# A change to a kernel

A Trainium2 kernel in raw Bass. Each change is traced through the code before it is run; then its result is given, and at the end why.

## The inputs

From the reference program:

~~~python
kernel_name = 'mk_gnn_preln_d2_gnn_r8_d3d61d'
~~~

The reference program's inputs, by name, type and shape:

~~~text
x: float32 [1250, 1024]
src: int32 [20000]
dst: int32 [20000]
edge_weight: float32 [20000]
L0_gnn_wenc: float32 [500, 1024]
L0_gnn_benc: float32 [500]
L0_gnn_wdec: float32 [1024, 500]
L0_gnn_bdec: float32 [1024]
L0_gnn_conv_weight: float32 [500, 500]
L0_gnn_lin_weight: float32 [500, 500]
L1_gnn_W: float32 [1024, 1024]
L1_gnn_b: float32 [1024]
~~~

## The kernel

This version passes the check below. Parts that the changes do not touch are left out, as marked.

~~~python
from contextlib import ExitStack
import concourse.bass as bass
from concourse import mybir
ALU = mybir.AluOpType
ACT = mybir.ActivationFunctionType
AX = mybir.AxisListType.X
F32 = mybir.dt.float32
F32R = mybir.dt.float32r
F16 = mybir.dt.float16
BF16 = mybir.dt.bfloat16
I32 = mybir.dt.int32
N = 1250
E = 20000
DIM = 1024
EMB = 500
PB = 125
NB = 10
FB = 4
KB = 8
NG = 5
GN = 250
# ... lines 22 to 29 left out
HW = NWIN // 2 + 1
# ... lines 31 to 38 left out
NXN = 6
# ... lines 40 to 44 left out
RA = R1 + 13120
A_SLOT = 10016
RC = RA + NG * A_SLOT
RH = RC + 25024
H_SLOT = 8000
RW = RH + NG * H_SLOT
# ... lines 51 to 53 left out
RX = RN + 4064
# ... lines 55 to 64 left out
class Signal:
    def __init__(self, sem, events, by=1):
# ... lines 67 to 69 left out
        self.values = {e: (i + 1) * by for i, e in enumerate(self.events)}
        self.n = 0
    def at(self, *event):
        return self.sem, self.values[event]
    def up(self, *event):
        assert self.events[self.n] == event, (self.events[self.n], event)
        self.n += 1
        return self.sem, self.by
# ... lines 78 to 81 left out
    def up(self):
        self.n += 1
        return self.sem, 1
    def now(self):
        return self.sem, self.n
def f32(ap):
    return ap.bitcast(F32)
def build(nc, x, src, dst, ew, dst_s, sd_rows, w_rows, wenc, benc, conv, lin, wdec, W, b, out):
# ... lines 90 to 92 left out
    def signal(name, events, by=1):
        return Signal(sem(name), events, by)
    def at(name, offset, shape, dt):
        return nc.alloc_sbuf_tensor_at(name, shape, dt, offset=SBUF0 + offset)
    small_at = [0]
    def small(name, shape, dt, width):
# ... lines 99 to 103 left out
        assert small_at[0] <= R1, small_at
# ... lines 105 to 117 left out
    col = {name: small(name, [128, NB], F32, 4) for name in
           ("ve", "sq", "ry", "rt", "rt2", "rstd", "nb", "sc2", "nb2", "degx", "deg", "dinv", "dsc", "dr",
            "va", "vx", "vb")}
    dq = small("dq", [128, NB, 3], F16, 2)
    edge_k = at("edge_k", R1, [128, 2, 2 * HW], BF16)
    edge_w = at("edge_w", R1 + 1024, [128, HW, 3, GB], BF16)
    iota_s = at("iota_s", R1 + 2560, [128, 128, GB], BF16)
    iota_m = iota_s[:, 0:KEYS, :]
    s_hot, m_hot = [], []
    for i, o in enumerate((R1 + 5088, RA + 4 * A_SLOT, RN + 4 * 4096)):
# ... lines 128 to 141 stand in the diff
    zlo = [at(f"zlo_{i}", RZ + i * Z_SLOT, [128, KB, GN], F32R) for i in range(2)]
    zhi = [at(f"zhi_{i}", RZ + i * Z_SLOT + 8000, [128, KB, GN], F32R) for i in range(2)]
    xn = [at(f"xn_{i}", RN + i * 4096 if i < 4 else RA + 3 * A_SLOT + (i - 4) * 4096, [128, DIM], F32) for i in range(NXN)]
    ra1 = RA + A_SLOT
    junk = at("junk", ra1, [128, 5, 500], BF16)
    wide = at("wide", RH + 4 * H_SLOT, [128, 2, DIM], BF16)
    d5 = at("d5", ra1 + 5024, [128, 500], I32)
    d16 = at("d16", ra1 + 7040, [128, 500], F16)
    o = ra1 + A_SLOT
# ... lines 151 to 153 left out
    assert 3072 + 6 * 1024 <= A_SLOT and 8192 <= A_SLOT
    o = RA
# ... lines 156 to 158 left out
    dinv_row = at("dinv_row", R1 + 8000, [128, N], F32)
    vjunk = at("vjunk", RX + 2 * A_SLOT, [128, N], BF16)
    assert RX + 2 * A_SLOT + 2500 <= REND
    cv32 = at("cv32", RN, [128, FB, EMB], F32)
    cvlo = at("cvlo", RN, [128, FB, EMB], F32R)
    cvhi = at("cvhi", RN + 8000, [128, FB, EMB], F32R)
    ln32 = at("ln32", RZ + Z_SLOT, [128, FB, EMB], F32)
    lnlo = at("lnlo", RZ + Z_SLOT, [128, FB, EMB], F32R)
    lnhi = at("lnhi", RZ + Z_SLOT + 8000, [128, FB, EMB], F32R)
# ... lines 168 to 178 stand in the diff
    bb = at("bb", RB, [128, DIM], F32)
    t32o = [RB + 4096, RB + 6144, R1 + 8192, R1 + 10240]
    t32 = [at(f"t32_{i}", t32o[i], [128, 512], F32) for i in range(4)]
    U_all = at("U_all", RH, [128, NG, KB, GN], F32)
    U_lo = at("U_lo", RH, [128, NG, KB, GN], F32R)
    U32, Ulo = ([a[:, u] for u in range(NG)] for a in (U_all, U_lo))
    RQ = RFREE + 3 * UNIT
# ... lines 186 to 196 left out
    Shi = [at(f"Shi_{i}", o, [128, 4, PB], F32R) for i, o in enumerate([RB + 2 * UNIT, RB + 3 * UNIT] + late[:4])]
    x1b = at("x1b", RG, [128, NB, DIM], F32)
    assert late[6] + UNIT <= RH and RB + 4 * UNIT <= REND
# ... lines 200 to 209 left out
    clt = [at(f"clt_{i}", o, [128, NB, PB], F16) for i, o in enumerate(
        (RFREE, RFREE + 2528, RH + 4 * H_SLOT, RH + 4 * H_SLOT + 2528))]
    assert RFREE + 2 * 2528 <= RC
    ps_all = ctx.enter_context(nc.psum_tensor("ps", [128, 8, 512], F32))
    ps = [ps_all[:, i, :] for i in range(8)]
    rows_d = nc.dram_tensor("rows_scratch", (2, N), F32).ap()
    dinv_d = nc.dram_tensor("dinv_scratch", (1, N), F32).ap()
    x1_d = nc.dram_tensor("x1_scratch", (NB, PB, DIM), F32).ap()
    c_d = nc.dram_tensor("c_scratch", (NT + 1, N), F16)
    clo_d = nc.dram_tensor("clo_scratch", (NB, PB, NB * PB), F16).ap()
    SLOTS = [("enc", g, f) for g in range(NG) for f in range(FB)] + [("conv", k) for k in range(NB)]
    NE = NG * FB
    SPLIT = 4 * GN // WD // BATCH
# ... lines 223 to 232 left out
    assert [i for h in hots for i in h] == list(range(NBATCH))
# ... lines 234 to 236 left out
        return range(i * BATCH, min(NWIN, (i + 1) * BATCH))
    WD_AT = ((0, 1), (2,), (3,), ())
    PAIRS = ((0, 1), (2, 3), (4,))
    SEQ = [("u", p, k) for p in range(len(PAIRS)) for k in range(KB)] + [("w", u, m) for u in range(NG) for m in ORDER]
    bank8 = {item: (2 + n) % 8 for n, item in enumerate(SEQ)}
    before8 = {item: SEQ[n - 8] if n >= 8 else None for n, item in enumerate(SEQ)}
    def turn_bank(k, h):
# ... lines 244 to 249 stand in the diff
        return [(i,) for i in range(n)]
    GF = [(g, f) for g in range(NG) for f in range(FB)]
    KC = [(k, c) for k in range(NB) for c in range(2)]
    d_d5 = signal("d_d5", [()], 16)
    d_xn = [signal(f"d_xn{i}", [(k,) for k in range(i, NB, NXN)], 16) for i in range(NXN)]
    d_we = [signal(f"d_we{f}", [()], 16) for f in range(FB)]
    d_be = signal("d_be", [()], 16)
# ... lines 257 to 260 left out
    d_drow = signal("d_drow", [()], 16)
    d_wd = signal("d_wd", [()], 16)
    d_c = signal("d_c", one(NB + 1), 16)
# ... lines 264 to 267 left out
    d_out = signal("d_out", [(u, half, c, i) for u in range(NG) for m, half, c in FINAL if (u, m) != (NG - 1, ORDER[-1])
# ... lines 269 to 279 left out
    norm_of = [n for n, (c0, c1) in enumerate(NORMS) for _ in range(c0, c1)]
# ... lines 281 to 291 left out
    enc_done = signal("enc_done", GF)
    hhi_ok = signal("hhi_ok", GF)
    hlo_ok = signal("hlo_ok", GF)
# ... lines 295 to 304 left out
    cvhi_ok = signal("cvhi_ok", one(2))
    cvlo_ok = signal("cvlo_ok", one(2))
    lnhi_ok = signal("lnhi_ok", [()])
    lnlo_ok = signal("lnlo_ok", [()])
    conv_done = signal("conv_done", one(NB))
    h2hi_ok = signal("h2hi_ok", one(NB))
    h2lo_ok = signal("h2lo_ok", one(NB))
# ... lines 312 to 322 stand in the diff
    sq_ok = signal("sq_ok", [()])
    dinv_ok = signal("dinv_ok", [()])
    va_ok = signal("va_ok", one(NB))
    wdhi_ok = signal("wdhi_ok", one(FB))
    wdlo_ok = signal("wdlo_ok", one(FB))
    dec_done = signal("dec_done", KC)
    x1_ok = signal("x1_ok", KC)
# ... lines 330 to 333 left out
    t32_ok = signal("t32_ok", KC)
# ... lines 335 to 342 left out
    W_SEQ = [e[1:] for e in SEQ if e[0] == "w"]
    S_ok = signal("S_ok", [(u, m) for u in range(NG) for m in (5, 2, 1, 6, 7)])
# ... lines 345 to 360 left out
    g_take = signal("g_take", [(k, what) for k in range(NB) for what in ("lo", "turn0", "turn1")])
# ... lines 362 to 365 left out
    clt_used = signal("clt_used", [("v", k) for k in range(NB)] + [("u", u) for u in range(NG)])
    vs, As, gs = Steps(sem("vector_step")), Steps(sem("scalar_step")), Steps(sem("general_step"))
    def sync(q):
# ... lines 369 to 393 left out
        with q.If(general > 0):
# ... lines 395 to 397 left out
            for i, (dest, s_ap) in enumerate(((ge_i[0:PB, 0, :], src), (ge_i[0:PB, 1, :], dst), (ge_w[0:PB, :], ew))):
# ... lines 399 to 404 left out
        q.dma_start(dinv_d[0].rearrange("(k p) -> p k", p=PB), col["dinv"][0:PB, :],
                    allow_slow_non_contiguous=True).then_inc(*d_dinv.up())
        q.wait_ge(*win_done.at(NWIN - 1))
        q.wait_ge(*settled.at())
        q.wait_ge(*d_dinv.at())
        q.dma_start(dinv_row[0:PB, :], dinv_d.to_broadcast([PB, N])).then_inc(*d_drow.up())
        for k in range(NB):
            q.wait_ge(*diagC.at(k))
            q.dma_start(c_d.ap()[k * PB:(k + 1) * PB, :], C[0:PB, k, :]).then_inc(*d_c.up(k))
# ... lines 414 to 420 stand in the diff
        q.wait_ge(*va_ok.at(NB - 1))
        q.wait_ge(*d_c.at(NB))
        for d in range(NB):
            q.dma_start(CT[:, d, :], bass.AP(tensor=c_d, offset=d * PB, ap=[[N, NT], [1, 128]]), transpose=True
                        ).then_inc(*d_ct.up(d))
        def load_clt(i, *event):
            q.dma_start(clt[i][0:PB].rearrange("p a c -> p (a c)"), clo_d[event[-1] * 2 + i % 2 if event[0] == "u" else event[-1]]
# ... lines 428 to 441 left out
        with q.If(general > 0):
            for u in range(NG):
# ... lines 444 to 450 left out
        for u in range(NG):
            for m, half, c in FINAL:
                k, cs = 2 * u + half, slice(512 * c, 512 * c + 512)
# ... lines 454 to 456 left out
                for i, (r0, r1) in enumerate(((0, 120), (120, PB))):
                    q.dma_start(out[k * PB + r0:k * PB + r1, cs], x1b[r0:r1, k, cs]).then_inc(*d_out.up(u, half, c, i))
        k = 2 * (NG - 1)
# ... lines 460 to 463 left out
        q.wait_ge(*d_out.at(NG - 1, 1, 0, 1))
# ... lines 465 to 467 left out
    def gpsimd(p):
# ... lines 469 to 474 left out
        for g in range(NG - 1):
            p.memset(f32(hhi[g][:, 0, :]), 1.0).then_inc(*one_row.up(g))
# ... lines 477 to 501 left out
        p.memset(f32(ouhi[0][:, 0, :]), 1.0).then_inc(*one_row0.up())
        p.wait_ge(*A_put.at(NU - 1))
        p.wait_ge(*made_v.at("loops"))
        for k in range(NB):
            d_ap = C[0:PB, k, k * PB:(k + 1) * PB]
            p.tensor_tensor(d_ap, d_ap, loops[0:PB, 0:PB], ALU.add).then_inc(*diagC.up(k))
        for k in range(NB - 1):
            for c in range(2):
                p.wait_ge(*t32_ok.at(k, c))
                cs = slice(512 * c, 512 * c + 512)
                p.tensor_tensor(glo[k][0:PB, cs], t32[(2 * k + c) % 4][0:PB, :], ghi[k][0:PB, cs], ALU.subtract
# ... lines 513 to 515 left out
        def row_sum(u, m):
            one_of, other, op = {5: ((0, 0), (0, 1), ALU.add), 2: ((1, 0), (1, 1), ALU.add), 1: ((0, 0), (1, 1), ALU.add),
                                 6: ((1, 0), (0, 0), ALU.subtract), 7: ((0, 1), (1, 1), ALU.subtract)}[m]
# ... lines 519 to 521 left out
        def row_lo(u, m):
            i = {3: 0, 4: 1}.get(m)
            of = S32[m][:, :, :] if i is None else quarter(u, i, i)
            o_ap = Slo[m][:, :, :] if i is None else Ulo[u][:, 4 * i:4 * i + 4, i * PB:i * PB + PB]
            p.wait_ge(*Shi_ok.at(u, m))
            p.tensor_tensor(o_ap, of, f32(Shi[W_SEQ.index((u, m)) % 6][:, :, :]), ALU.subtract).then_inc(*Slo_ok.up(u, m))
        p.wait_ge(*Blo_ok.at(3))
        p.wait_ge(*bias_ok.at(NB - 1))
        for u in range(NG):
# ... lines 531 to 547 left out
    def scalar(a):
# ... lines 549 to 558 left out
        def block_mean(k):
            a.wait_ge(*d_xn[k % NXN].at(k))
            a.activation(wide[0:PB, 0], xn[k % NXN][0:PB, :], ACT.Copy, scale=1.0 / DIM,
# ... lines 562 to 566 left out
        def wenc_hi(f):
            a.wait_ge(*d_we[f].at())
            a.activation(wehi[f][:, :, :], we32[f][:, :, :], ACT.Copy).then_inc(*whi_a.up(f))
        def z_relu(k, h):
            kw = dict(scale=col["rstd"][0:PB, k:k + 1], bias=col["nb"][0:PB, k:k + 1])
            part = xn[k % NXN][0:PB, 512 * h:512 * h + 512]
            a.wait_ge(*norm_ok.at(norm_of[k]))
            a.activation(part, part, ACT.Relu, **kw).then_inc(*relu_a.up(k, h))
# ... lines 575 to 582 left out
        def enc_sigmoid(s):
# ... lines 584 to 587 left out
            a.activation(h32[g][0:PB, f, :], ps[s % 3][0:PB, 0:GN], ACT.Sigmoid, bias=benc_t[0:PB, f:f + 1])
            if f == 0 and g < NG - 1:
                a.wait_ge(*one_row.at(g))
            a.activation(hhi[g][0:PB, f, :], ps[s % 3][0:PB, 0:GN], ACT.Sigmoid, bias=benc_t[0:PB, f:f + 1]
                         ).then_inc(*hhi_ok.up(g, f))
        def adj_evac(u):
            bank = 3 + u % 3
            v = ps[bank][0:PB, 0:500].rearrange("p (w x l a) -> p x a w l", w=WD, x=2, l=WD, a=NB)
            g, d0 = divmod(u * 25, GN)
            a.wait_ge(*win_done.at(u * WD + WD - 1))
            a.activation(C[0:PB, :, u * 25:u * 25 + 25].rearrange("p a (w l) -> p a w l", w=WD), v[:, 0], ACT.Copy)
            a.activation(A32[g][0:PB, :, d0:d0 + 25].rearrange("p a (w l) -> p a w l", w=WD), v[:, 1], ACT.Copy
                         ).then_inc(*A_put.up(u))
        def conv_evac_hi(k):
            a.wait_ge(*conv_done.at(k))
            a.activation(h2hi[0:PB, k, :], ps[(NE + k) % 3][0:PB, 0:EMB], ACT.Copy).then_inc(*h2hi_ok.up(k))
# ... lines 604 to 614 left out
        for s, slot in enumerate(SLOTS):
# ... lines 616 to 640 left out
            if s == 5:
                a.wait_ge(*key_turn.at(0))
                a.activation(edge_k[:, :, :].rearrange("p k (t w) -> p (k t) w", t=2),
                             ps[3][:, :].bitcast(BF16)[:, 0:512].rearrange("p (k w) -> p k w", w=128)[:, :, 0:HW], ACT.Copy
# ... lines 645 to 657 left out
            if s in (17, 18):
                js = slice(2 * s - 34, 2 * s - 32)
                a.wait_ge(*d_cv.at())
                a.activation(cvhi[:, js, :], cv32[:, js, :], ACT.Copy).then_inc(*cvhi_ok.up(s - 17))
            if s == 19:
                a.wait_ge(*d_lin.at())
                a.activation(lnhi[:, :, :], ln32[:, :, :], ACT.Copy).then_inc(*lnhi_ok.up())
            if slot[0] == "conv":
                conv_evac_hi(slot[1])
        def split_A(g, s0):
            if (g, s0) == (0, 0):
# ... lines 669 to 682 stand in the diff
                a.wait_ge(*deg_a.at(k - 2))
            a.activation(vjunk[0:PB, :], C[0:PB, k, :], ACT.Copy, accum_out=col["deg"][0:PB, k:k + 1]
# ... lines 685 to 704 stand in the diff
            a.wait_ge(*ve_ok.at(k))
            a.activation(col["sq"][0:PB, k:k + 1], col["ve"][0:PB, k:k + 1], ACT.Sqrt).then_inc(*sqk_ok.up(k))
        def norm2_apply(k):
            kw = dict(scale=col["sc2"][0:PB, k:k + 1], bias=col["nb2"][0:PB, k:k + 1])
            a.wait_ge(*nb2_ok.at(k))
            a.activation(ghi[k][0:PB, :], x1[0:PB, k, :], ACT.Relu, **kw).then_inc(*ghi_ok.up(k))
            for c in range(2):
# ... lines 712 to 720 left out
        def u_evac(p, k):
            us = PAIRS[p]
            a.wait_ge(*u_done.at(p, k))
            a.activation(U_all[:, us[0]:us[-1] + 1, k, :],
                         ps[bank8["u", p, k]][:, 0:len(us) * GN].rearrange("p (g n) -> p g n", n=GN), ACT.Copy
                         ).then_inc(*u_put.up(p, k))
        def W_hi(m):
# ... lines 728 to 734 left out
            a.activation(Bhi[m][:, :, :], B32[B_OF[m]][:, :, :], ACT.Copy).then_inc(*Bhi_ok.up(m))
        def row_hi(u, m):
# ... lines 737 to 746 left out
            a.activation(Shi[n % 6][:, :, :], of, ACT.Copy).then_inc(*Shi_ok.up(u, m))
# ... lines 748 to 763 left out
        for n, (u, m) in enumerate(W_SEQ):
            if n >= 4:
                row_hi(u, m)
        k = 2 * (NG - 1)
        for i in range(2):
            cs = slice(256 * i, 256 * i + 256)
            a.wait_ge(*half_ok.at(i))
            a.dma_start(out[k * PB + 120:(k + 1) * PB, cs], x1b[120:PB, k, cs]).then_inc(*d_side.up(i))
    def vector(v):
        v.memset(onesf[:, :], 1.0).then_inc(*made_v.up("ones"))
        v.memset(col["degx"][:, :], 0.0)
        v.memset(col["vx"][:, :], 0.0).then_inc(*vs.up())
        zeros = vs.now()
        v.wait_ge(*made_p.at("thr"))
        v.tensor_scalar(thr_half[:, :], thr[:, :], 0.5, None, ALU.subtract).then_inc(*made_v.up("thr_half"))
# ... lines 779 to 789 left out
        def find_windows(t):
            v.wait_ge(*counted.at(t))
            v.tensor_scalar(cnt[0:HW, t:t + 1], cnt[0:HW, t:t + 1], 0.5, NSAMP / 2 - 1.0, ALU.mult, ALU.add).then_inc(*vs.up())
            v.wait_ge(*vs.now())
            v.tensor_scalar(row_i[0:HW, t:t + 1], cnt[0:HW, t:t + 1], 0.0, None, ALU.max).then_inc(*row_ok.up(t))
        def with_eps(c0, c1, scale=1.0):
            return v.tensor_scalar(col["ve"][0:PB, c0:c1], mv[0:PB, c0:c1, 1], scale, EPS, ALU.mult, ALU.add)
        def norm_step(n):
            c0, c1 = NORMS[n]
            cs = slice(c0, c1)
            var, d = col["ve"][0:PB, cs], col["rstd"][0:PB, cs]
            y, t, t2 = (col[name][0:PB, cs] for name in ("ry", "rt", "rt2"))
# ... lines 802 to 805 left out
            elif c0 < 6:
                with_eps(c0, c0 + 1).then_inc(*vs.up())
                with_eps(c0 + 1, c1, 1.0 / DIM).then_inc(*vs.up())
            else:
                with_eps(c0, c1, 1.0 / DIM).then_inc(*vs.up())
            v.wait_ge(*vs.now())
            v.tensor_scalar(y.bitcast(I32), var.bitcast(I32), -0.5, float(0x5F3759DF), ALU.mult, ALU.add).then_inc(*vs.up())
            for new in (y, y, d):
                v.wait_ge(*vs.now())
                v.tensor_tensor(t, y, y, ALU.mult).then_inc(*vs.up())
                v.wait_ge(*vs.now())
                v.scalar_tensor_tensor(t2, t, -0.5, var, ALU.mult, ALU.mult).then_inc(*vs.up())
# ... lines 818 to 821 left out
            v.scalar_tensor_tensor(col["nb"][0:PB, cs], mv[0:PB, cs, 0], -1.0, d, ALU.mult, ALU.mult).then_inc(*norm_ok.up(n))
        def z_lo(k):
            g, i = divmod(k, 2)
            for h in range(2):
                o_ap = zlo[g % 2][:, 4 * h:4 * h + 4, i * PB:i * PB + PB]
# ... lines 827 to 830 left out
        def wenc_lo(f):
            v.wait_ge(*(whi_a if f else whi_p).at(f))
            v.tensor_tensor(welo[f][:, :, :], we32[f][:, :, :], f32(wehi[f][:, :, :]), ALU.subtract).then_inc(*wlo_ok.up(f))
# ... lines 834 to 863 left out
        def edge_keys():
            src_i = sdw[0:HW, :, 0, :]
            K = [k[0:HW] for k in kf]
            v.wait_ge(*d_gat[0].at())
            v.wait_ge(*d_gat[2].at())
            v.tensor_scalar(K[1], src_i, 1.0 / PB, -0.496, ALU.mult, ALU.add).then_inc(*vs.up())
# ... lines 870 to 872 left out
            v.tensor_scalar(K[3], K[1], MAGIC, None, ALU.add).then_inc(*vs.up())
# ... lines 874 to 877 left out
            v.tensor_scalar(K[1], K[3], MAGIC, None, ALU.subtract).then_inc(*vs.up())
            v.wait_ge(*vs.now())
            v.scalar_tensor_tensor(kb[0:HW, 0], K[1], -float(PB), K[0], ALU.mult, ALU.add).then_inc(*key_ok.up("s"))
            v.tensor_tensor(K[4], K[1], K[2], ALU.add).then_inc(*vs.up())
            v.wait_ge(*vs.now())
            v.tensor_copy(kb[0:HW, 1], K[4]).then_inc(*key_ok.up("key"))
            v.tensor_scalar(K[3], K[4], 0.0, None, ALU.is_ge).then_inc(*vs.up())
            v.wait_ge(*vs.now())
            v.scalar_tensor_tensor(K[5], K[4], float(KEYS), K[3], ALU.is_lt, ALU.mult).then_inc(*vs.up())
            v.wait_ge(*vs.now())
            v.tensor_reduce(got[0:HW, :], K[5].rearrange("p a e -> p (a e)"), AX, ALU.add).then_inc(*key_ok.up("got"))
        def edge_weights():
            K = [k[0:HW] for k in kf]
# ... lines 891 to 894 left out
            v.tensor_tensor(K[0], ww[0:HW], kb[0:HW, 2], ALU.subtract).then_inc(*vs.up())
            v.wait_ge(*vs.now())
            v.tensor_copy(kb[0:HW, 3], K[0]).then_inc(*vs.up())
            v.wait_ge(*vs.now())
            v.tensor_tensor(K[2], K[0], kb[0:HW, 3], ALU.subtract).then_inc(*vs.up())
            v.wait_ge(*vs.now())
            v.tensor_copy(kb[0:HW, 4], K[2]).then_inc(*key_ok.up("w"))
# ... lines 902 to 916 left out
        for s, slot in enumerate(SLOTS):
# ... lines 918 to 943 left out
            if s in (18, 19):
                js = slice(2 * s - 36, 2 * s - 34)
                v.wait_ge(*cvhi_ok.at(s - 18))
                v.tensor_tensor(cvlo[:, js, :], cv32[:, js, :], f32(cvhi[:, js, :]), ALU.subtract).then_inc(*cvlo_ok.up(s - 18))
# ... lines 948 to 951 left out
            if s == NE:
                v.wait_ge(*lnhi_ok.at())
                v.tensor_tensor(lnlo[:, :, :], ln32[:, :, :], f32(lnhi[:, :, :]), ALU.subtract).then_inc(*lnlo_ok.up())
# ... lines 955 to 961 left out
        with v.If(general > 0):
# ... lines 963 to 970 left out
            v.memset(loops[0:PB, :], 0.0).then_inc(*gs.up())
            v.wait_ge(*gs.now())
            v.tensor_copy(ge_f[0:PB, 0:2, :], ge_i[0:PB]).then_inc(*gs.up())
            for j in range(3):
                v.wait_ge(*gs.now())
                v.tensor_copy(ge_b[0:PB, :], ge_w[0:PB, :]).then_inc(*gs.up())
                v.wait_ge(*gs.now())
                v.tensor_copy(ge_f[0:PB, 2 + j, :], ge_b[0:PB, :]).then_inc(*gs.up())
                v.wait_ge(*gs.now())
                v.tensor_tensor(ge_w[0:PB, :], ge_w[0:PB, :], ge_f[0:PB, 2 + j, :], ALU.subtract).then_inc(*gs.up())
            v.wait_ge(*gs.now())
            lo = g_clo[0:PB].rearrange("p a c -> p (a c)")
            for k in range(NB):
                with v.Fori(0, CH) as i:
# ... lines 985 to 990 left out
                    for j in range(3):
                        ins = v.tensor_scalar(go_d[0:PB, 1 + j, :], gi_d[0:PB, :], d, ge_f[0:PB, 2 + j, bass.ds(i, 1)],
                                              ALU.is_equal, ALU.mult)
# ... lines 994 to 997 left out
                for g in range(NG):
                    bk, c0 = divmod(g * GN, 500)
                    v.tensor_copy(A32[g][0:PB, k, :], ps[3 + bk][0:PB, c0:c0 + GN])
                for bk, c0, c1 in BANKS:
                    v.tensor_copy(C[0:PB, k, c0:c1], ps[bk][0:PB, 0:c1 - c0]).then_inc(*gs.up())
                    v.wait_ge(*gs.now())
                    ins = v.tensor_tensor(lo[:, c0:c1], ps[bk][0:PB, 0:c1 - c0], C[0:PB, k, c0:c1], ALU.subtract)
                ins.then_inc(*g_take.up(k, "lo"))
                v.wait_ge(*g_take.at(k, "lo"))
                v.wait_ge(*zeros)
                v.tensor_reduce(col["degx"][0:PB, k:k + 1], lo, AX, ALU.add).then_inc(*gs.up())
# ... lines 1009 to 1015 left out
            v.wait_ge(*g_take.at(NB - 1, "turn1"))
            v.wait_ge(*gs.now())
            v.memset(got[:, :], 0.0).then_inc(*settled.up())
        h2lo_ok.n = h2lo_ok.values[NB - 2,] - 1
        settled.n = 0
        with v.Else():
            v.memset(got[:, :], 0.0).then_inc(*settled.up())
# ... lines 1023 to 1058 stand in the diff
                v.tensor_tensor(deg, col["deg"][0:PB, :], col["degx"][0:PB, :], ALU.add).then_inc(*dr_ok.up())
                v.wait_ge(*sq_ok.at())
                v.reciprocal(y, col["sq"][0:PB, :]).then_inc(*vs.up())
                v.wait_ge(*vs.now())
                v.tensor_tensor(t, y, y, ALU.mult).then_inc(*vs.up())
                v.wait_ge(*vs.now())
                v.tensor_tensor(t2, t, deg, ALU.mult).then_inc(*vs.up())
                v.wait_ge(*vs.now())
                v.tensor_scalar(t, t2, -0.5, 1.5, ALU.mult, ALU.add).then_inc(*vs.up())
                v.wait_ge(*vs.now())
                v.tensor_tensor(col["dinv"][0:PB, :], t, y, ALU.mult).then_inc(*dinv_ok.up())
                v.wait_ge(*dinv_ok.at())
                v.tensor_scalar(col["dsc"][0:PB, :], col["dinv"][0:PB, :], 1.0 / GSCALE, None, ALU.mult).then_inc(*vs.up())
        dsc_ready = vs.now()
        with v.If(general > 0):
            v.memset(ps[7][0:PB, 0:32], 0.0).then_inc(*gs.up())
            v.tensor_scalar(col["dr"][0:PB, :], col["dinv"][0:PB, :], GSCALE, None, ALU.mult).then_inc(*gs.up())
            for j in range(3):
                v.wait_ge(*gs.now())
                ins = v.tensor_copy(dq[0:PB, :, j], col["dr"][0:PB, :])
                if j < 2:
                    ins.then_inc(*gs.up())
                    v.wait_ge(*gs.now())
                    v.tensor_tensor(col["dr"][0:PB, :], col["dr"][0:PB, :], dq[0:PB, :, j], ALU.subtract).then_inc(*gs.up())
# ... lines 1083 to 1085 left out
            v.tensor_reduce(col["dr"][0:PB, :], ps[7][0:PB, 0:30].rearrange("p (k j) -> p k j", j=3), AX, ALU.add
                            ).then_inc(*gs.up())
            v.wait_ge(*gs.now())
            v.tensor_scalar(col["vx"][0:PB, :], col["dr"][0:PB, :], 1.0 / GSCALE, None, ALU.mult).then_inc(*gs.up())
            v.wait_ge(*gs.now())
        v.wait_ge(*va_ok.at(NB - 1))
        v.tensor_tensor(col["vx"][0:PB, :], col["va"][0:PB, :], col["vx"][0:PB, :], ALU.add).then_inc(*vs.up())
        v.wait_ge(*vs.now())
        v.tensor_tensor(col["vb"][0:PB, :], col["vx"][0:PB, :], col["dinv"][0:PB, :], ALU.mult).then_inc(*vs.up())
        vb_ready = vs.now()
        def residual(k, c):
# ... lines 1097 to 1099 left out
            v.tensor_tensor(r, r, ps[dec_bank(k, c)][0:PB, 0:512], ALU.add).then_inc(*x1_ok.up(k, c))
        def norm2_stats(k, c):
            v.wait_ge(*x1_ok.at(k, c))
            return v.bn_stats(stats[0:PB, k, c, :], x1[0:PB, k, 512 * c:512 * c + 512])
        def norm2_step(k, n):
            ks = slice(k, k + 1)
            y, t, t2, var, r, s2 = (col[name][0:PB, ks] for name in ("ry", "rt", "rt2", "ve", "rstd", "sc2"))
            if n == 0:
                v.wait_ge(*sqk_ok.at(k))
                v.reciprocal(y, col["sq"][0:PB, ks]).then_inc(*vs.up())
            else:
                v.wait_ge(*step_done[0])
            if n == 1:
                v.tensor_tensor(t, y, y, ALU.mult).then_inc(*vs.up())
            if n == 2:
                v.tensor_tensor(t2, t, var, ALU.mult).then_inc(*vs.up())
            if n == 3:
                v.tensor_scalar(t, t2, -0.5, 1.5, ALU.mult, ALU.add).then_inc(*vs.up())
            if n == 4:
                v.tensor_tensor(r, t, y, ALU.mult).then_inc(*vs.up())
            if n == 5:
                v.tensor_scalar(s2, r, col["dinv"][0:PB, ks], GSCALE, ALU.mult, ALU.mult).then_inc(*vs.up())
            if n == 6:
                v.scalar_tensor_tensor(col["nb2"][0:PB, ks], mv[0:PB, k, 0:1], -1.0, s2, ALU.mult, ALU.mult
# ... lines 1124 to 1148 left out
        for c in range(2):
            cs = slice(512 * c, 512 * c + 512)
            v.wait_ge(*t32_ok.at(k, c))
            v.tensor_tensor(glo[k][0:PB, cs], t32[(2 * k + c) % 4][0:PB, :], ghi[k][0:PB, cs], ALU.subtract
# ... lines 1153 to 1156 left out
        for k in range(NB):
            v.wait_ge(*(glo_p.at(k, 1) if k < NB - 1 else glo_v.at(k, 1)))
            v.scalar_tensor_tensor(x1[0:PB, k, :], bb[0:PB, :], col["vb"][0:PB, k:k + 1], x1[0:PB, k, :], ALU.mult, ALU.add
                                   ).then_inc(*bias_ok.up(k))
        v.tensor_scalar(col["dr"][0:PB, :], col["dsc"][0:PB, :], -1.0, None, ALU.mult).then_inc(*vs.up())
# ... lines 1162 to 1164 left out
        def W_lo(m):
            v.wait_ge(*Bhi_ok.at(m))
            v.tensor_tensor(Blo[m][:, :, :], B32[B_OF[m]][:, :, :], f32(Bhi[m][:, :, :]), ALU.subtract
# ... lines 1168 to 1170 left out
        W_sum(1, "S1", "B11", "B22", ALU.add)
# ... lines 1172 to 1198 left out
        for i, done in enumerate((half_done.at(), w_done.at(*LAST))):
            r = x1b[0:PB, k, 256 * i:256 * i + 256]
            v.wait_ge(*done)
            v.scalar_tensor_tensor(r, ps[(bank8[("w", *LAST)] + i) % 8][0:PB, 256 * i:256 * i + 256], col["dsc"][0:PB, k:k + 1], r,
                                   ALU.mult, ALU.add).then_inc(*half_ok.up(i))
    def tensor(t):
        def mm(o_ap, lhsT, rhs, start, stop):
            return t.matmul(o_ap, lhsT, rhs, start=start, stop=stop)
# ... lines 1207 to 1232 left out
        def enc(s, ws):
            g, f = SLOTS[s][1:]
            i = g % 2
            o_ap = slot_bank(s)[0:PB, 0:GN]
# ... lines 1237 to 1258 left out
        def first_hi(f):
            o_ap = slot_bank(f)[0:PB, 0:GN]
            t.wait_ge(*(whi_a if f else whi_p).at(f))
            for k in range(KB):
                mm(o_ap, wehi[f][:, k, :], zhi[0][:, k, :], k == 0, False)
                mm(o_ap, wehi[f][:, k, :], zlo[0][:, k, :], False, False)
        def first_lo(f):
            t.wait_ge(*wlo_ok.at(f))
            for k in range(KB):
                ins = mm(ps[f % 3][0:PB, 0:GN], welo[f][:, k, :], zhi[0][:, k, :], False, k == KB - 1)
            ins.then_inc(*enc_done.up(0, f))
        def conv_block(s, ws):
# ... lines 1271 to 1273 left out
            o_ap = slot_bank(s)[0:PB, 0:EMB]
            if k == 0:
                t.wait_ge(*cvhi_ok.at(1))
            for j in range(FB):
                L, H = hlo[g][0:PB, j, n0:n0 + PB], hhi[g][0:PB, j, n0:n0 + PB]
                if i == 0:
                    t.wait_ge(*hhi_ok.at(g, j))
                mm(o_ap, H, cvhi[0:PB, j, :], j == 0, False)
                if (k, j) == (0, 0):
                    t.wait_ge(*cvlo_ok.at(1))
                mm(o_ap, H, cvlo[0:PB, j, :], False, False)
                if i == 0:
                    t.wait_ge(*hlo_ok.at(g, j))
                ins = mm(o_ap, L, cvhi[0:PB, j, :], False, j == FB - 1)
# ... lines 1288 to 1292 left out
        def adj_window(w):
# ... lines 1294 to 1301 left out
            S, bank = s_hot[r][:, q, :, g], ps[3 + u % 3]
            o_a = bank[:, 100 * pos + KEYS:100 * pos + 100]
            mm(bank[:, 100 * pos:100 * pos + 100], S, m_hot[r][:, q, 0:2, :, g], True, False)
# ... lines 1305 to 1308 left out
        for r in range(5):
            ins = mm(ps[r][0:HW, 0:500], identh[0:5, r:r + 1].to_broadcast([5, HW]), d16[0:5, :], True, True)
        ins.then_inc(*spread.up())
        for _ in range(WARM):
            mm(ps[7][:, 0:128], identh[:, :], identh[:, :], True, True)
# ... lines 1314 to 1316 left out
        for s, slot in enumerate(SLOTS):
# ... lines 1318 to 1329 left out
            if s == 5:
                for n, (bank, kinds) in enumerate(((3, (0, 1)), (4, (2, 3, 4)))):
                    view = ps[bank][:, :].bitcast(BF16)
# ... lines 1333 to 1335 left out
                    for m, kind in enumerate(kinds):
# ... lines 1337 to 1340 left out
                mm(ps[5][0:1, 0:1], got[0:HW, 0:1], onesf[0:HW, 0:1], True, True).then_inc(*got_sum.up())
        t.wait_ge(*flag_ok.at())
        general = t.value_load(flag[0:1, 0:1])
        def count_again():
# ... lines 1345 to 1348 left out
            for k in range(NB):
                if k:
                    t.wait_ge(*g_take.at(k - 1, "turn1"))
                for bk, c0, c1 in BANKS:
                    for half in range(2):
                        mm(ps[bk + 3 * half][0:PB, 0:c1 - c0], gz[0:PB, 0:PB], gz[0:PB, 0:c1 - c0], True, False)
                bk, c0 = divmod(k * PB, 500)
                mm(ps[bk][0:PB, c0:c0 + PB], identb[0:PB, 0:PB], identb[0:PB, 0:PB], False, False).then_inc(g_empty, 1)
                with t.Fori(0, CH):
                    t.wait_ge(g_full, 1)
                    t.sem_clear(g_full)
                    for bk, c0, c1 in BANKS:
                        mm(ps[bk][0:PB, 0:c1 - c0], go_s[0:PB, 0:PB], go_d[0:PB, 0, c0:c1], False, False)
                        for j in range(3):
                            ins = mm(ps[3 + bk][0:PB, 0:c1 - c0], go_s[0:PB, 0:PB], go_d[0:PB, 1 + j, c0:c1], False, False)
                    ins.then_inc(g_empty, 1)
                for bk, c0, c1 in BANKS:
                    for half in range(2):
                        ins = mm(ps[bk + 3 * half][0:PB, 0:c1 - c0], gz[0:PB, 0:PB], gz[0:PB, 0:c1 - c0], False, True)
                ins.then_inc(*g_sums.up(k, "sum"))
                t.wait_ge(*g_take.at(k, "lo"))
                for half in range(2):
                    view = ps[6 + half][0:PB, :].bitcast(F16).rearrange("p (j c) -> p j c", c=128)[:, :, 0:PB]
# ... lines 1372 to 1377 stand in the diff
                t.wait_ge(*oulo_ok.at(*GF[n - 6]))
            elif n < 3:
# ... lines 1380 to 1409 stand in the diff
                    agg_edges(g, fo)
        def degrees_extra():
            t.wait_ge(*g_dq.at())
            for k in range(NB):
                i = k % 2
                t.wait_ge(*clt_in[i].at("v", k))
                for d in range(NB):
                    ins = mm(ps[7][0:PB, 3 * k:3 * k + 3], clt[i][0:PB, d, :], dq[0:PB, d, :], d == 0, d == NB - 1)
                ins.then_inc(*clt_used.up("v", k))
        def decode():
# ... lines 1420 to 1426 stand in the diff
                    for j in range(FB):
                        K = PB + 1 if j == 0 else PB
                        H, L = ouhi[g][0:K, j, ns], oulo[g][0:PB, j, ns]
                        if m == 0:
# ... lines 1431 to 1441 stand in the diff
            if b4 is None:
                if bank < 6:
                    t.wait_ge(*x1_ok.at(*KC[18 + bank if bank < 2 else 12 + bank]))
            else:
                t.wait_ge(*(u_put.at(*b4[1:]) if b4[0] == "u" else last_term(*b4[1:])))
            return ps[bank]
        def u_mm(k, bank, p, d):
            us = PAIRS[p]
            o_ap, ct = bank[:, 0:len(us) * GN], CT[0:PB, d, us[0] * GN:(us[-1] + 1) * GN]
            ks = slice(k * 128, (k + 1) * 128)
            if p == 0:
                t.wait_ge(*ghi_ok.at(d))
            mm(o_ap, ghi[d][0:PB, ks], ct, d == 0, False)
            if p == 0:
                t.wait_ge(*(glo_p.at(d, 1) if d < NB - 1 else glo_v.at(d, 1)))
            return mm(o_ap, glo[d][0:PB, ks], ct, False, d == NB - 1)
        def u_extra(p, ks, banks):
            for n, u in enumerate(PAIRS[p]):
                for i in range(2):
                    t.wait_ge(*clt_in[2 * n + i].at("u", u))
                for k in ks:
                    for i in range(2):
                        for d in range(NB):
                            for part in (ghi, glo):
                                ins = mm(banks[k][:, n * GN + i * PB:n * GN + (i + 1) * PB],
                                         part[d][0:PB, k * 128:(k + 1) * 128], clt[2 * n + i][0:PB, d, :], False, False)
                if ks[-1] == KB - 1:
                    ins.then_inc(*clt_used.up("u", u))
        def u_group(p, extra):
# ... lines 1471 to 1481 left out
            for k in range(KB):
                bank = bank_of(("u", p, k))
                for d in range(NB - 1):
                    u_mm(k, bank, p, d)
                if extra:
                    u_extra(p, [k], {k: bank})
                u_mm(k, bank, p, NB - 1).then_inc(*u_done.up(p, k))
        def w_product(u, m):
            o_ap = bank_of(("w", u, m))[0:PB, 0:512]
            H = Shi[W_SEQ.index((u, m)) % 6]
            i = {3: 0, 4: 1}.get(m)
            L = Slo[m] if i is None else Ulo[u][:, 4 * i:4 * i + 4, i * PB:i * PB + PB]
# ... lines 1494 to 1496 left out
            for j in range(4):
                mm(o_ap, H[:, j, :], Bhi[m][:, j, :], j == 0, False)
            if u == 0:
                t.wait_ge(*Blo_ok.at(m))
            for j in range(4):
                mm(o_ap, H[:, j, :], Blo[m][:, j, :], False, False)
            t.wait_ge(*Slo_ok.at(u, m))
            for j in range(4):
                ins = mm(o_ap, L[:, j, :], Bhi[m][:, j, :], False, j == 3)
            ins.then_inc(*w_done.up(u, m))
        def last_product(u, m):
            H, L = Shi[W_SEQ.index((u, m)) % 6], Slo[m]
# ... lines 1509 to 1513 left out
            for i, done in enumerate((half_done, w_done)):
                cs, bank = slice(256 * i, 256 * i + 256), banks[i]
                for j in range(4):
                    mm(bank[0:PB, cs], H[:, j, :], Bhi[m][:, j, cs], j == 0, False)
                    mm(bank[0:PB, cs], H[:, j, :], Blo[m][:, j, cs], False, False)
                    ins = mm(bank[0:PB, cs], L[:, j, :], Bhi[m][:, j, cs], False, j == 3)
# ... lines 1520 to 1535 left out
        for done in (agg_done, dec_done, u_done, w_done, half_done):
# ... lines 1537 to 1602 left out
~~~

## The check

Each version is built for the chip and then run in the instruction-level simulator with its race detector on. The run must end, and the outputs must be finite and agree with the reference within bounds. A version can fail by a data race, a semaphore race, a deadlock, NaN or inf, wrong values, a read of memory that it has not written, or a refusal by the build. The simulator fills memory that was never written with NaN and refuses most reads of bytes that still belong to an earlier tile.

## Change 1, to the kernel above

~~~diff
--- before.py
+++ after.py
@@ -128,14 +128,15 @@
         s_hot.append(at(f"s_hot{i}", o, [128, BATCH // GB, 128, GB], BF16))
         m_hot.append(at(f"m_hot{i}", o + 2048, [128, BATCH // GB, 4, KEYS, GB], BF16))
     assert R1 + 5088 + 5248 <= RA and 5248 <= A_SLOT and RN + 4 * 4096 + 5248 <= REND
-    A32 = [at(f"A32_{g}", RA + g * A_SLOT, [128, NB, GN], F32) for g in range(NG)]
-    Alo = [at(f"Alo_{g}", RA + g * A_SLOT, [128, NB, GN], F32R) for g in range(NG)]
+    A_all = at("A_all", RA, [128, NG, A_SLOT // 4], F32)
+    A_lo = at("A_lo", RA, [128, NG, A_SLOT // 4], F32R)
+    A32, Alo = ([a[:, g, 0:NB * GN].rearrange("p (k n) -> p k n", n=GN) for g in range(NG)] for a in (A_all, A_lo))
     C = at("C", RC, [128, NB, N], F16)
     CT = at("CT", RH - NB * 2 * NT, [128, NB, NT], F16)
     assert RFREE + 2 * 2528 <= RH - NB * 2 * NT
     h32 = [at(f"h32_{g}", RH + g * H_SLOT, [128, FB, GN], F32) for g in range(NG)]
-    hlo = [at(f"hlo_{g}", RH + g * H_SLOT, [128, FB, GN], F32R) for g in range(NG)]
-    hhi = [at(f"hhi_{g}", RH + g * H_SLOT + 4000, [128, FB, GN], F32R) for g in range(NG)]
+    h_all = at("h_all", RH, [128, NG, 2, FB, GN], F32R)
+    hlo, hhi = ([h_all[:, g, i] for g in range(NG)] for i in range(2))
     we32 = [at(f"we32_{f}", RW + f * 8000, [128, KB, PB], F32) for f in range(FB)]
     welo = [at(f"welo_{f}", RW + f * 8000, [128, KB, PB], F32R) for f in range(FB)]
     wehi = [at(f"wehi_{f}", RW + f * 8000 + 4000, [128, KB, PB], F32R) for f in range(FB)]
@@ -168,11 +169,14 @@
     h2hi = at("h2hi", RW, [128, NB, EMB], F32R)
     h2lo = at("h2lo", RW + 20000, [128, NB, EMB], F32R)
     Ahi = [at(f"Ahi_{i}", RX + i * A_SLOT, [128, NB, GN], F32R) for i in range(2)]
+    Ahi_last = at("Ahi_last", RC, [128, 2, NB, GN], F32R)
     oulo = [at("oulo_0", R1, [128, FB, GN], F32R)] + hlo[:NG - 1]
     ouhi = [at("ouhi_0", R1 + 4000, [128, FB, GN], F32R)] + hhi[:NG - 1]
     wd32 = at("wd32", RA, [128, FB, DIM], F32)
     wdlo = at("wdlo", RA, [128, FB, DIM], F32R)
-    wdhi = at("wdhi", RA + 2 * A_SLOT, [128, FB, DIM], F32R)
+    wdhi = [at(f"wdhi_{j}", o, [128, DIM], F32R) for j, o in enumerate(
+        [RA + 16384 + j * 4096 for j in range(3)] + [RH + 4 * H_SLOT])]
+    assert 16384 + 3 * 4096 <= 3 * A_SLOT
     x1 = at("x1", RW, [128, NB, DIM], F32)
     ghi = [at(f"ghi_{i}", RG + i * 4096, [128, DIM], F16) for i in range(NB)]
     glo = [at(f"glo_{i}", RG + i * 4096 + 2048, [128, DIM], F16) for i in range(NB)]
@@ -244,6 +248,14 @@
         return 5 - h if k in (1, 3) else 6 + h
     def agg_bank(g, fo):
         return (g * FB + fo) % 6
+    def agg_put(g, fo):
+        return ps[agg_bank(min(g, NG - 2), fo)][0:PB, GN:2 * GN] if g == NG - 1 else ps[agg_bank(g, fo)][0:PB, 0:GN]
+    def A_hi(g):
+        return Ahi[g % 2] if g < NG - 2 else Ahi_last[:, g - (NG - 2)]
+    AGG = [(g, fo, (g,) if g < NG - 2 else (g, g + 1),
+            [(g + 1, 5 * fo)] if g + 1 < NG - 2 and fo < 2 else
+            [(n, 5 * fo - 5) for n in (NG - 2, NG - 1)] if g + 1 == NG - 2 and fo in (1, 2) else [])
+           for g in range(NG - 1) for fo in range(FB)]
     def dec_bank(k, c):
         return (2 * k + c) % 6
     def one(n):
@@ -312,11 +324,13 @@
     settled = signal("settled", [()])
     one_row0 = signal("one_row0", [()])
     diagC = signal("diagC", one(NB))
-    ahi_ok = signal("ahi_ok", [(g, q) for g in range(NG) for q in (0, 5)])
-    alo_ok = signal("alo_ok", [(g, q) for g in range(NG) for q in (0, 5)])
-    agg_done = signal("agg_done", GF)
-    ouhi_ok = signal("ouhi_ok", GF)
-    oulo_ok = signal("oulo_ok", GF)
+    A_PARTS = [(g, q) for g in range(NG - 2) for q in (0, 5)] + [(g, q) for q in (0, 5) for g in (NG - 2, NG - 1)]
+    ahi_ok = signal("ahi_ok", A_PARTS)
+    alo_ok = signal("alo_ok", A_PARTS)
+    agg_done = signal("agg_done", GF[:-FB])
+    OU_PARTS = GF[:(NG - 2) * FB] + [(g, fo) for fo in range(FB) for g in (NG - 2, NG - 1)]
+    ouhi_ok = signal("ouhi_ok", OU_PARTS)
+    oulo_ok = signal("oulo_ok", OU_PARTS)
     deg_a = signal("deg_a", [(k,) for k in range(0, NB, 2)])
     deg_v = signal("deg_v", [(k,) for k in range(1, NB, 2)])
     dr_ok = signal("dr_ok", [()])
@@ -414,7 +428,7 @@
         q.dma_start(c_d.ap()[N:NT + 1, :], C[0:NT + 1 - N, 0, :]).then_inc(*d_c.up(NB))
         q.wait_ge(*agg_done.at(1, FB - 1))
         q.dma_start(wd32[:, :, :], wdec).then_inc(*d_wd.up())
-        q.wait_ge(*agg_done.at(NG - 1, FB - 1))
+        q.wait_ge(*agg_done.at(NG - 2, FB - 1))
         for k in range(NB):
             q.dma_start(x1[:, k, :], x[k]).then_inc(*d_x1[k].up("x"))
         q.dma_start(bb[0:PB, :], b.to_broadcast([PB, DIM])).then_inc(*d_bb.up())
@@ -669,14 +683,17 @@
                 a.wait_ge(*A_put.at(NU - 1))
                 a.wait_ge(*settled.at())
                 a.wait_ge(*conv_done.at(NB - 1))
-            if g >= 2:
-                a.wait_ge(*agg_done.at(g - 2, FB - 1))
-            a.activation(Ahi[g % 2][0:PB, s0:s0 + 5, :], A32[g][0:PB, s0:s0 + 5, :], ACT.Copy).then_inc(*ahi_ok.up(g, s0))
+            if g == 2:
+                a.wait_ge(*agg_done.at(0, FB - 1))
+            if g > 2:
+                a.wait_ge(*va_ok.at(NB - 1))
+                a.wait_ge(*d_c.at(NB))
+            a.activation(A_hi(g)[0:PB, s0:s0 + 5, :], A32[g][0:PB, s0:s0 + 5, :], ACT.Copy).then_inc(*ahi_ok.up(g, s0))
         def agg_evac(g, fo):
             if (g, fo) == (0, 0):
                 a.wait_ge(*one_row0.at())
-            a.wait_ge(*agg_done.at(g, fo))
-            a.activation(ouhi[g][0:PB, fo, :], ps[agg_bank(g, fo)][0:PB, 0:GN], ACT.Copy).then_inc(*ouhi_ok.up(g, fo))
+            a.wait_ge(*agg_done.at(min(g, NG - 2), fo))
+            a.activation(ouhi[g][0:PB, fo, :], agg_put(g, fo), ACT.Copy).then_inc(*ouhi_ok.up(g, fo))
         def degree(k):
             a.wait_ge(*diagC.at(k))
             if k >= 2:
@@ -685,20 +702,20 @@
                          ).then_inc(*deg_a.up(k))
         split_A(0, 0)
         split_A(0, 5)
-        for g in range(NG):
-            for fo in range(FB):
-                agg_evac(g, fo)
-                if g + 1 < NG and fo < 2:
-                    split_A(g + 1, 5 * fo)
-                if g == 0:
-                    for k in range(fo * 4, min(NB, fo * 4 + 4), 2):
-                        degree(k)
-                if g == NG - 1:
-                    if fo == 0:
-                        a.wait_ge(*d_wd.at())
-                    for j in WD_AT[fo]:
-                        a.activation(wdhi[:, j, :], wd32[:, j, :], ACT.Copy).then_inc(*wdhi_ok.up(j))
+        for g, fo, groups, parts in AGG:
+            for n in groups:
+                agg_evac(n, fo)
+            for part in parts:
+                split_A(*part)
             if g == 0:
+                for k in range(fo * 4, min(NB, fo * 4 + 4), 2):
+                    degree(k)
+            if g == NG - 2:
+                if fo == 0:
+                    a.wait_ge(*d_wd.at())
+                for j in WD_AT[fo]:
+                    a.activation(wdhi[j][:, :], wd32[:, j, :], ACT.Copy).then_inc(*wdhi_ok.up(j))
+            if (g, fo) == (0, FB - 1):
                 a.wait_ge(*dr_ok.at())
                 a.activation(col["sq"][0:PB, :], col["dr"][0:PB, :], ACT.Sqrt).then_inc(*sq_ok.up())
         def norm2_root(k):
@@ -1023,36 +1040,36 @@
             last_lo()
         def split_A(g, s0):
             v.wait_ge(*ahi_ok.at(g, s0))
-            v.tensor_tensor(Alo[g][0:PB, s0:s0 + 5, :], A32[g][0:PB, s0:s0 + 5, :], f32(Ahi[g % 2][0:PB, s0:s0 + 5, :]),
+            v.tensor_tensor(Alo[g][0:PB, s0:s0 + 5, :], A32[g][0:PB, s0:s0 + 5, :], f32(A_hi(g)[0:PB, s0:s0 + 5, :]),
                             ALU.subtract).then_inc(*alo_ok.up(g, s0))
         def agg_evac(g, fo):
-            v.wait_ge(*ouhi_ok.at(g, fo))
-            v.tensor_tensor(oulo[g][0:PB, fo, :], ps[agg_bank(g, fo)][0:PB, 0:GN], f32(ouhi[g][0:PB, fo, :]), ALU.subtract
+            v.wait_ge(*ouhi_ok.at(g if g < NG - 2 else NG - 1, fo))
+            v.tensor_tensor(oulo[g][0:PB, fo, :], agg_put(g, fo), f32(ouhi[g][0:PB, fo, :]), ALU.subtract
                             ).then_inc(*oulo_ok.up(g, fo))
         split_A(0, 0)
         split_A(0, 5)
-        for g in range(NG):
-            for fo in range(FB):
-                agg_evac(g, fo)
-                if g + 1 < NG and fo < 2:
-                    split_A(g + 1, 5 * fo)
-                if g == 0:
-                    for k in range(fo * 4 + 1, min(NB, fo * 4 + 4), 2):
-                        v.wait_ge(*diagC.at(k))
-                        v.tensor_reduce(col["deg"][0:PB, k:k + 1], C[0:PB, k, :], AX, ALU.add).then_inc(*deg_v.up(k))
-                if g == 1:
-                    if fo == 0:
-                        v.wait_ge(*d_drow.at())
-                    for k in range(3 * fo, min(NB, 3 * fo + 3)):
-                        if k:
-                            v.wait_ge(*va_ok.at(k - 1))
-                        v.tensor_tensor_reduce(vjunk[0:PB, :], C[0:PB, k, :], dinv_row[0:PB, :], 1.0, 0.0, ALU.mult, ALU.add,
-                                               col["va"][0:PB, k:k + 1]).then_inc(*va_ok.up(k))
-                if g == NG - 1:
-                    for j in WD_AT[fo]:
-                        v.wait_ge(*wdhi_ok.at(j))
-                        v.tensor_tensor(wdlo[:, j, :], wd32[:, j, :], f32(wdhi[:, j, :]), ALU.subtract).then_inc(*wdlo_ok.up(j))
+        for g, fo, groups, parts in AGG:
+            for n in groups:
+                agg_evac(n, fo)
+            for part in parts:
+                split_A(*part)
             if g == 0:
+                for k in range(fo * 4 + 1, min(NB, fo * 4 + 4), 2):
+                    v.wait_ge(*diagC.at(k))
+                    v.tensor_reduce(col["deg"][0:PB, k:k + 1], C[0:PB, k, :], AX, ALU.add).then_inc(*deg_v.up(k))
+            if g == 1:
+                if fo == 0:
+                    v.wait_ge(*d_drow.at())
+                for k in range(3 * fo, min(NB, 3 * fo + 3)):
+                    if k:
+                        v.wait_ge(*va_ok.at(k - 1))
+                    v.tensor_tensor_reduce(vjunk[0:PB, :], C[0:PB, k, :], dinv_row[0:PB, :], 1.0, 0.0, ALU.mult, ALU.add,
+                                           col["va"][0:PB, k:k + 1]).then_inc(*va_ok.up(k))
+            if g == NG - 2:
+                for j in WD_AT[fo]:
+                    v.wait_ge(*wdhi_ok.at(j))
+                    v.tensor_tensor(wdlo[:, j, :], wd32[:, j, :], f32(wdhi[j][:, :]), ALU.subtract).then_inc(*wdlo_ok.up(j))
+            if (g, fo) == (0, FB - 1):
                 y, t, t2, deg = (col[name][0:PB, :] for name in ("ry", "rt", "rt2", "dr"))
                 v.wait_ge(*deg_a.at(NB - 2))
                 v.wait_ge(*deg_v.at(NB - 1))
@@ -1372,6 +1389,9 @@
                     for j in range(5):
                         ins = t.transpose(view[:, j, :], g_clo[0:PB, 5 * half + j, :], identh[0:PB, 0:PB])
                     ins.then_inc(*g_sums.up(k, f"turn{half}"))
+        def agg_sums(g, fo):
+            bank = ps[agg_bank(g, fo)]
+            return bank[0:PB, 0:GN] if g < NG - 2 else bank[0:PB, 0:2 * GN].rearrange("p (g n) -> p g n", n=GN)
         def agg_lin(g, fo):
             n = g * FB + fo
             if n >= 6:
@@ -1380,30 +1400,36 @@
                 t.wait_ge(*h2lo_ok.at(7 + n))
             else:
                 t.wait_ge(*A_put.at(NU - 1))
-            o_ap, fs = ps[n % 6][0:PB, 0:GN], slice(fo * PB, fo * PB + PB)
+            o_ap, fs = agg_sums(g, fo), slice(fo * PB, fo * PB + PB)
             if n == 0:
                 t.wait_ge(*lnhi_ok.at())
             for j in range(FB):
-                H, L = hhi[g][0:PB, j, :], hlo[g][0:PB, j, :]
+                gs = g if g < NG - 2 else slice(g, NG)
+                H, L = h_all[0:PB, gs, 1, j, :], h_all[0:PB, gs, 0, j, :]
                 mm(o_ap, lnhi[0:PB, j, fs], H, j == 0, False)
                 mm(o_ap, lnhi[0:PB, j, fs], L, False, False)
                 if (n, j) == (0, 0):
                     t.wait_ge(*lnlo_ok.at())
                 mm(o_ap, lnlo[0:PB, j, fs], H, False, False)
         def agg_edges(g, fo):
-            o_ap, fs = ps[agg_bank(g, fo)][0:PB, 0:GN], slice(fo * PB, fo * PB + PB)
+            o_ap, fs = agg_sums(g, fo), slice(fo * PB, fo * PB + PB)
+            last = g if g < NG - 2 else NG - 1
             for k in range(NB):
                 hi, lo = h2hi[0:PB, k, fs], h2lo[0:PB, k, fs]
+                if g < NG - 2:
+                    H, L = Ahi[g % 2][0:PB, k, :], Alo[g][0:PB, k, :]
+                else:
+                    H, L = Ahi_last[0:PB, :, k, :], A_lo[0:PB, g:NG, k * GN:(k + 1) * GN]
                 if k % 5 == 0 and fo == 0:
-                    t.wait_ge(*ahi_ok.at(g, k))
-                mm(o_ap, hi, Ahi[g % 2][0:PB, k, :], False, False)
+                    t.wait_ge(*ahi_ok.at(last, k))
+                mm(o_ap, hi, H, False, False)
                 if k % 5 == 0 and fo == 0:
-                    t.wait_ge(*alo_ok.at(g, k))
-                mm(o_ap, hi, Alo[g][0:PB, k, :], False, False)
-                ins = mm(o_ap, lo, Ahi[g % 2][0:PB, k, :], False, k == NB - 1)
+                    t.wait_ge(*alo_ok.at(last, k))
+                mm(o_ap, hi, L, False, False)
+                ins = mm(o_ap, lo, H, False, k == NB - 1)
             ins.then_inc(*agg_done.up(g, fo))
         def aggregate():
-            for g in range(NG):
+            for g in range(NG - 1):
                 for fo in range(FB):
                     agg_lin(g, fo)
                 for fo in range(FB):
@@ -1420,7 +1446,7 @@
             for k in range(NB):
                 for c in range(2):
                     m = 2 * k + c
-                    t.wait_ge(*(x1_ok.at(*KC[m - 6]) if m >= 6 else oulo_ok.at(*GF[18 + m if m < 2 else 12 + m])))
+                    t.wait_ge(*(x1_ok.at(*KC[m - 6]) if m >= 6 else oulo_ok.at(*((NG - 1, m) if m < FB else (NG - 3, m - 2)))))
                     g, i = divmod(k, 2)
                     ns, cs = slice(i * PB, i * PB + PB), slice(512 * c, 512 * c + 512)
                     o_ap = ps[dec_bank(k, c)][0:PB, 0:512]
@@ -1431,11 +1457,11 @@
                             t.wait_ge(*wdhi_ok.at(j))
                         if c == 0 and i == 0:
                             t.wait_ge(*oulo_ok.at(g, j))
-                        mm(o_ap, H, wdhi[0:K, j, cs], j == 0, False)
+                        mm(o_ap, H, wdhi[j][0:K, cs], j == 0, False)
                         if m == 0:
                             t.wait_ge(*wdlo_ok.at(j))
                         mm(o_ap, H, wdlo[0:K, j, cs], False, False)
-                        ins = mm(o_ap, L, wdhi[0:PB, j, cs], False, j == FB - 1)
+                        ins = mm(o_ap, L, wdhi[j][0:PB, cs], False, j == FB - 1)
                     ins.then_inc(*dec_done.up(k, c))
         def bank_of(item):
             b4, bank = before8[item], bank8[item]
~~~

### Trace

1. Hunks in order.
 - A32/Alo become views of A_all/A_lo at RA. hlo/hhi become views of h_all at RH.
 - Ahi_last is new at RC. wdhi becomes four tiles: three from RA+16384, and one at RH+4*H_SLOT.
 - agg_put, A_hi and AGG are new helpers.
 - ahi_ok, alo_ok, agg_done, ouhi_ok and oulo_ok get new event lists.
 - The sync queue's x1 load waits for agg_done (3,3).
 - Scalar and vector loops run over AGG; split_A and agg_evac change waits and buffers.
 - The tensor engine sums groups 3 and 4 as one, 500 columns wide.
 - decode gets new bank waits and the wdhi[j] operands.

2. Layout of the views. An A slot is 10016 bytes, so A_SLOT//4 = 2504 elements; `a[:, g, 0:NB * GN]` takes 2500 of them and slot g begins at RA + g*10016, as before. h_all holds 2*4*250*4 = 8000 bytes per group, which equals H_SLOT. Index 0 is hlo at +0 and index 1 is hhi at +4000. The bytes match the old addresses.

3. Do the wide operands obey the engine? `h_all[0:PB, gs, 1, j, :]` with gs = 3:5 is [125, 2, 250], step 2000 elements. `Ahi_last[0:PB, :, k, :]` steps 2500, and `A_lo[0:PB, g:NG, k*GN:(k+1)*GN]` steps 2504. All carry F32R, and partitions come from dim 0. The output is columns 0:500 of one bank, 2000 bytes. The Trainium skill's PSUM page limits a matmul to one 2 KiB bank, and this is inside it. The k = 9 slice of A_lo ends at 2500, inside the row.

4. Event orders. A_PARTS is (0,0),(0,5),(1,0),(1,5),(2,0),(2,5),(3,0),(4,0),(3,5),(4,5). Both engines do the two splits of group 0 first. AGG then gives (1,0),(1,5) at g=0, fo=0,1; (2,0),(2,5) at g=1; at g=2, fo=1 gives (3,0),(4,0) and fo=2 gives (3,5),(4,5). The asserts of `up` hold. OU_PARTS is groups 0 to 2, then (3,0),(4,0),(3,1),(4,1) and so on; AGG's groups (3,4) at each fo match. agg_done has 16 events and aggregate runs g=0..3.

5. Does Ahi_last overwrite a live C? It covers RC..RC+20000, inside C's 25000 bytes. After the pool adds, the readers of C are the degree sums, the va reductions and the DMAs to c_d. Scalar issues `a.wait_ge(*va_ok.at(NB - 1))` and `a.wait_ge(*d_c.at(NB))` for g > 2. d_c at NB is 11*16 = 176, the sum of every increment on that semaphore, so it shows all eleven DMAs landed. va_ok(9) follows the vector's waits for deg_a(8) and deg_v(9), so both kinds of degree readers are finished. The pool adds precede through diagC. All readers are closed.

6. Can those waits lock? va_ok(9) rises in the vector's (1,3) step. It needs d_drow, which needs the dinv row from the end of (0,3). That needs sq_ok, issued by scalar at (0,3). Scalar waits only at (2,1). The sync queue issues the d_c copies before its wait for agg_done(1,3), and its printed waits before them ask for diagC, settled, win_done and d_dinv. None depends on the scalar's (2,1) step. The chain ends.

7. CT is at RH - NB*2*NT, over the same bytes as Ahi_last, and if NT is about 1264 it reaches the tail of Alo[4] too. The CT DMAs follow, on the issuing queue, `q.wait_ge(*agg_done.at(NG - 2, FB - 1))`. agg_done(3,3) is the last edges matmul. The vector's reads of Ahi_last precede alo_ok(4,5), which the tensor engine waited for. CT therefore comes last.

8. Tensor waits in agg_edges. For g=3, last = 4: at k=0 ahi_ok(4,0) has value 8 and includes (3,0) at 7; at k=5 it is 10. alo_ok is the same. For g=0, ahi_ok(0,0) is 1. Ahi[0] is reused for g=2 after agg_done(0,3); Ahi[1] serves only g=1.

9. PSUM banks. n = 12..15 use banks 0..3, waiting for oulo_ok of n-6: (1,2),(1,3),(2,0),(2,1), whose banks were 0,1,2,3. These evacuations precede the (2,1) splits on both engines, so there is no cycle. Is there a scalar and vector collision on a shared bank? Scalar reads columns 0:250 then 250:500; vector waits `ouhi_ok.at(... NG - 1, fo)` for both halves, so it starts after scalar's second read. Scalar then moves to another bank. The start flag clears the bank's has_written bits, not its data, and is set on j == 0 only, before either half accumulates, so both sums survive.

10. In-place outputs. ouhi[4] is hhi[3] and oulo[4] is hlo[3], which are now read by the joint agg_lin(3, fo). Could fo=0's evacuation damage operands for fo=1? aggregate does all four agg_lin before any agg_edges, and evacuation waits for agg_done(3,0). The skill's tensor engine page says matmuls finish in program order, so all lin reads are finished. ouhi[3] = hhi[2] was last read in group 2's lin. The row of ones for j=0 in hhi[3] is written by the one_row memset over g=0..3, and the evacuation writes only partitions 0:125.

11. wdhi placement. wd32 covers RA..RA+16384, in slots 0 and 1, loaded after agg_done(1,3). wdhi[0..2] cover RA+16384..RA+28672, in slots 1 and 2, below slot 3 at RA+30048. Scalar writes them in AGG step (3,0) and later, after agg_done(3,0), when Alo[2] is no longer read. wdhi[3] needs 4096 bytes at RH+32000: hlo[4] plus 96 bytes of hhi[4]. It is written at (3,2), after all lin reads. Vector subtracts after wdhi_ok(j), and scalar and tensor agree on j order 0,1,2,3.

12. Who else uses RH+4*H_SLOT while decode reads wdhi[3]? U_all's group 4 is written by u_evac of pair 2, after decode. clt[2] and clt[3] also lie there; by index they are for "u" terms of odd u, and only under general. Their load waits are left out. RFREE's value is also left out, though wdhi[0..2] end lower than the old wdhi's RA+36416.

13. decode's waits. m=0..3 wait oulo_ok(4,m), whose bank is m. m=4 waits (2,2), n=10, bank 4; m=5 waits (2,3), n=11, bank 5. Those are the last users of each bank. Operands: oulo_ok(g,j) implies ouhi, wdhi_ok and wdlo_ok are waited at m=0. `wdhi[j][0:K, cs]` with K=126 reads rows written by the 128-partition copy. That is complete.

14. x1 now loads over h2hi/h2lo after agg_done(3,3), the last reader of h2. sq_ok remains after the (0,3) work on both engines, so its order with the degree events is kept.

15. Weighing: no printed line yields a fault. The riskiest access is Ahi_last over C and under CT, closed by the va_ok and d_c waits in front and by the agg_done(NG-2, FB-1) wait behind. The residue is the unseen load of clt[2] against wdhi[3] on the general path. The forecast is a pass.

Verdict before the run: it passes the check (chance of passing: 85 in 100).

### Result

The version passed the check. It also gave the right result on a Trainium2 chip.

## Why change 1 passed

A near version failed with a data race:

~~~text
PsumBankConflict: PSUM bank conflict (core 0): DVE READ(ps) and the earlier Activation READ(ps) both use PSUM bank 0, partitions 0-31, and nothing orders them: the earlier instruction is Activation instruction #240 and engine DVE is only synchronized with Activation instructions through #239.
Prior Instruction I-1163 : ACT Activation wait:S[agg_done]>=13 out=[dt.float32r@h_all_97_set+7000:[[10000, 125], [1, 250]]] in=[dt.float32@ps_set+250:[[4096, 125], [1, 250]], 0, 1, 0] func=ActivationFunctionType.Copy  update:S[ouhi_ok]++1
[cut]
~~~

From that version to this one:

~~~diff
--- before.py
+++ after.py
@@ -1044,5 +1044,5 @@
                             ALU.subtract).then_inc(*alo_ok.up(g, s0))
         def agg_evac(g, fo):
-            v.wait_ge(*ouhi_ok.at(g, fo))
+            v.wait_ge(*ouhi_ok.at(g if g < NG - 2 else NG - 1, fo))
             v.tensor_tensor(oulo[g][0:PB, fo, :], agg_put(g, fo), f32(ouhi[g][0:PB, fo, :]), ALU.subtract
                             ).then_inc(*oulo_ok.up(g, fo))
~~~

Groups 3 and 4 now share one bank per `fo`: `agg_put(3, fo)` is columns 0:250 and `agg_put(4, fo)` is 250:500 of the same bank. Scalar reads both halves in turn, while vector follows with its own reads. The deciding rule comes from the message and the Trainium skill's PSUM page: two engines may not use one bank × quadrant at once, reads included, even on disjoint columns.

The line that keeps it right is `v.wait_ge(*ouhi_ok.at(g if g < NG - 2 else NG - 1, fo))`. OU_PARTS lists (3, fo) and then (4, fo), so vector starts only when both scalar reads are complete.

The near version waited for `ouhi_ok.at(g, fo)`. For (3, 0) that counted scalar's first read only. The message shows the second: `in=[dt.float32@ps_set+250`, with `S[agg_done]>=13`, the value of (3, 0), and output offset 7000, which is hhi[3], that is ouhi[4]. Vector was synchronized through #239, and the unordered read is #240. The DVE instruction is not printed; it is likely the subtraction for (3, 0).

In the kernel before the change each (g, fo) sum had a bank to itself for its turn among the six. There `ouhi_ok.at(g, fo)` covered scalar's only read of that bank in that turn.

The trace in hindsight. The forecast was right. Step 9 decided it: it asked about a scalar and vector collision on the shared bank and closed it with the wait on `NG - 1`, the very line the near version lacks. Recounted: ahi_ok(4,0) is 8, d_c at NB is 176, the old wdhi ended at RA+36416, and wdhi[3] covers 4000 bytes plus 96. Steps 7 and 12 leaned on the unprinted NT, RFREE and clt load waits. The simulator pass and the chip run settle only the path that the inputs took; whether the inputs take the general branch is not shown, so wdhi[3] against clt[2] there counts as not run.

To carry over. When a change puts two outputs that had their own PSUM banks into one bank, check that the second engine waits for the first engine's last access to that bank, not only for the half it consumes.
